# A change to a kernel

A Trainium2 kernel in raw Bass. Each change is traced through the code before it is run; then its result is given, and at the end why.

## The inputs

From the reference program:

~~~python
kernel_name = 'mk_conv_preact_d2_conv_nchw512_9b6a3e'
_drawn_inputs = setup_inputs
def setup_inputs(seed: int = 0):
    np.random.seed(seed)
    _w = jnp.asarray
    def _rec_inputs():
        import jax
        import jax.numpy as jnp
        _gk = jax.random.key(seed)
        x = -0.000125 + 0.9999 * jax.random.normal(jax.random.fold_in(_gk, 1), (16, 512, 64, 64), jnp.float32)
        return x
    x = _rec_inputs()
    def _L0_conv_setup():
        import jax, jax.numpy as jnp
        import numpy as np
        THRESHOLD = 0.625
        key = jax.random.key(seed)
        k1, k2 = jax.random.split(key)
        x = jax.random.normal(k1, (16, 512, 64, 64), dtype=jnp.float32)
        negative_dict = 0.02 * jax.random.truncated_normal(k2, -2.0, 2.0, (512, 512), dtype=jnp.float32)
        return {'x': x, 'negative_dict': negative_dict}
    _L0_conv_all = _L0_conv_setup()
    _L0_conv_in = {k: v for k, v in _L0_conv_all.items() if k in ('negative_dict', )}
    del _L0_conv_all
    def _L1_conv_setup():
        import jax, jax.numpy as jnp
        import numpy as np
        from jax import lax
        B, C, H, W = (32, 512, 56, 56)
        CO = 512
        EPS = 1e-05
        def binarize(x):
            xc = jnp.clip(x, -1.0, 1.0)
            return xc + lax.stop_gradient(jnp.sign(x) - xc)
        def batchnorm(y, g, b, m, v):
            inv = g * lax.rsqrt(v + EPS)
            return y * inv[None, :, None, None] + (b - m * inv)[None, :, None, None]
        key = jax.random.key(seed)
        ks = jax.random.split(key, 11)
        return {'x': jax.random.normal(ks[0], (B, C, H, W), dtype=jnp.float32), 'w_dw': jax.random.normal(ks[1], (C, 1, 3, 3), dtype=jnp.float32), 'w_pw': jax.random.normal(ks[2], (CO, C, 1, 1), dtype=jnp.float32), 'g1': jax.random.uniform(ks[3], (C,), dtype=jnp.float32), 'b1': jax.random.normal(ks[4], (C,), dtype=jnp.float32), 'm1': jax.random.normal(ks[5], (C,), dtype=jnp.float32), 'v1': jax.random.uniform(ks[6], (C,), dtype=jnp.float32), 'g2': jax.random.uniform(ks[7], (CO,), dtype=jnp.float32), 'b2': jax.random.normal(ks[8], (CO,), dtype=jnp.float32), 'm2': jax.random.normal(ks[9], (CO,), dtype=jnp.float32), 'v2': jax.random.uniform(ks[10], (CO,), dtype=jnp.float32)}
    _L1_conv_all = _L1_conv_setup()
    _L1_conv_in = {k: v for k, v in _L1_conv_all.items() if k in ('w_dw', 'w_pw', 'g1', 'b1', 'm1', 'v1', 'g2', 'b2', 'm2', 'v2', )}
    del _L1_conv_all
    return {
        "x": x,
        "L0_conv_negative_dict": _L0_conv_in["negative_dict"],
        "L1_conv_w_dw": _L1_conv_in["w_dw"],
        "L1_conv_w_pw": _L1_conv_in["w_pw"],
        "L1_conv_g1": _L1_conv_in["g1"],
        "L1_conv_b1": _L1_conv_in["b1"],
        "L1_conv_m1": _L1_conv_in["m1"],
        "L1_conv_v1": _L1_conv_in["v1"],
        "L1_conv_g2": _L1_conv_in["g2"],
        "L1_conv_b2": _L1_conv_in["b2"],
        "L1_conv_m2": _L1_conv_in["m2"],
        "L1_conv_v2": _L1_conv_in["v2"],
    }
def setup_inputs(seed=0):
    import zlib
    import numpy as np
    out = dict(_drawn_inputs(seed))
    spreads = {}
    factors = {'L1_conv_b2': 2.703}
    for name, (base, spread) in spreads.items():
        noise = np.random.default_rng([zlib.crc32(name.encode()), seed]).standard_normal(out[name].shape)
        drawn = base * np.exp(spread * noise) if base else spread * noise
        out[name] = jnp.asarray(drawn.astype(out[name].dtype))
    for name, factor in factors.items():
        out[name] = (out[name] * factor).astype(out[name].dtype)
    return out
~~~

## The kernel

This version passes the check below. Parts that the changes do not touch are left out, as marked.

~~~python
import concourse.bass as bass
from concourse import mybir
from contextlib import ExitStack
FP32 = mybir.dt.float32
FP16 = mybir.dt.float16
BF16 = mybir.dt.bfloat16
FP8 = mybir.dt.float8e4
U32 = mybir.dt.uint32
I32 = mybir.dt.int32
ALU = mybir.AluOpType
ACT = mybir.ActivationFunctionType
AX = mybir.AxisListType
P = 128
NI, C, H, W = 16, 512, 64, 64
PIX = H * W
KC = C // P
NB = 8
ROWS = H // NB
BP = PIX // NB
NT = BP // P
ND = 512
GROUP = C // 32
GN_EPS = 1e-5
BN_EPS = 1e-5
G_SCALE = 16.0
D_SCALE = 64.0
SQ_SCALE = 0.25
# ... lines 28 to 33 stand in the diff
    engine.wait_ge(sem, value)
def wait_apart(engine, begun, *waits):
    waits = [(sem, value if isinstance(value, int) else engine.to_reg(value)) for sem, value in waits]
    engine.wait_ge(begun, 1)
    for sem, value in waits:
        at_least(engine, sem, value)
def conv_net(nc, x, dic, w_dw, w_pwT, bn, out):
# ... lines 41 to 44 left out
    with ctx:
        def sb(name, shape, dt):
            return ctx.enter_context(nc.sbuf_tensor(name, shape, dt))
        def pb(name, shape, dt):
            return ctx.enter_context(nc.psum_tensor(name, shape, dt))
        def sem(name):
            return ctx.enter_context(nc.semaphore(name))
        X = sb("X", [P, 2, KC, PIX], FP32)
        g_ring = sb("g_ring", [P, 2, BP], FP32)
        g_hi = sb("g_hi", [P, 2, KC, BP], FP16)
        g_lo = sb("g_lo", [P, 2, KC, BP], FP16)
        sq_ring = sb("sq_ring", [P, 2, BP], FP32)
        sq_sum = sb("sq_sum", [P, BP], FP32)
        sq_hi = sb("sq_hi", [P, 2, BP], FP16)
# ... lines 59 to 72 stand in the diff
        top_at = sb("top_at", [P, 2, NT, 8], U32)
        n2 = sb("n2", [P, 2, NT], FP32)
        q_min = sb("q_min", [P, NT], FP32)
        taken = sb("taken", [P, NT], FP32)
# ... lines 77 to 84 left out
        var = sb("var", [P, KC], FP32)
# ... lines 86 to 93 left out
        neg_mean = sb("neg_mean", [P, KC], FP32)
# ... lines 95 to 97 left out
        bn_a = sb("bn_a", [P, 2, KC], FP32)
        bn_r = sb("bn_r", [P, 2, KC], FP32)
        bn_q = sb("bn_q", [P, 2, KC], FP32)
# ... lines 101 to 106 stand in the diff
        d_q = sb("d_q", [P, KC], FP32)
        d_s = sb("d_s", [P, KC], FP32)
        sim = [pb(f"sim{i}", [P, ND], FP32) for i in range(2)]
        back = pb("back", [P, BP], FP32)
        misc = pb("misc", [P, BP], FP32)
        dwp = [pb(f"dwp{i}", [P, BP], FP32) for i in range(2)]
        pwp = [pb(f"pwp{i}", [P, BP], FP32) for i in range(2)]
        dict_rows = rows[:, 0]
        unit_rows = rows[:, 1]
        pw_raw = X[:, 1, 0, 0:KC * C].rearrange("p (k n) -> p k n", k=KC)
        zero_row = g_ring[0:1, 0, :]
        loaded = [sem(f"loaded{b}") for b in range(NB)]
        stored = [sem(f"stored{b}") for b in range(NB)]
        const_in = sem("const_in")
        begun = sem("begun")
# ... lines 122 to 124 left out
        pool_setup = sem("pool_setup")
# ... lines 126 to 131 left out
        stat = sem("stat")
        stat_bn = sem("stat_bn")
        stat_mm = sem("stat_mm")
# ... lines 135 to 150 left out
        gsel_ok = sem("gsel_ok")
        sel_ok = sem("sel_ok")
        x1_ok = sem("x1_ok")
# ... lines 154 to 160 stand in the diff
        out_ok = sem("out_ok")
        def px(b):
# ... lines 163 to 194 stand in the diff
                period(p, 1, True)
                period(p + 1, 0, True)
            period(NI - 1, 1, False)
            period(NI, 0, False)
            for b in range(NB):
                sp.wait_ge(stored[b], 16 * NI)
        @block.gpsimd
        def _(pool):
            pool.memset(g_ring[:, 0, :], 0.0).then_inc(zero_ok, 1)
            pool.sem_inc(begun, 1)
            pool.memset(ident[:], 0.0).then_inc(id_ok, 1)
            pool.memset(group_mean[:], 1.0 / GROUP).then_inc(id_ok, 1)
            pool.memset(ones16[:], 1.0).then_inc(pool_setup, 1)
            pool.memset(plane[:], 0.0).then_inc(pool_setup, 1)
            pool.wait_ge(id_ok, 2)
            pool.affine_select(out=ident[:], in_=ident[:], compare_op=ALU.not_equal, fill=1.0, base=0,
                               pattern=[[-1, P]], channel_multiplier=1).then_inc(id_ok, 1)
            gv = group_mean[:].rearrange("p (a c) -> p a c", c=GROUP)
            pool.affine_select(out=gv, in_=gv, compare_op=ALU.is_ge, fill=0.0, base=0,
                               pattern=[[-GROUP, P // GROUP], [0, GROUP]],
# ... lines 215 to 220 stand in the diff
            def prepare(p, b):
                s = b % 2
                def add_squares(k):
                    pool.wait_ge(sq_ok, cnt(p, b, KC, k + 1))
                    at_least(pool, acc, cnt(p, b, 5, k - 1))
                    pool.tensor_tensor(sq_sum[:], sq_ring[:, 0] if k == 1 else sq_sum[:],
                                       sq_ring[:, k % 2], ALU.add).then_inc(acc, 1)
                for k in range(KC):
                    pool.wait_ge(g_ok, cnt(p, b, KC, k + 1))
                    pool.wait_ge(hi_ok, cnt(p, b, KC, k + 1))
                    pool.tensor_tensor(g_lo[:, s, k], g_ring[:, k % 2], g_hi[:, s, k],
                                       ALU.subtract).then_inc(lo_ok, 1)
# ... lines 233 to 236 left out
                wait_apart(pool, begun, (acc, cnt(p, b, 5, 3)))
                pool.tensor_copy(sq_hi[:, s], sq_sum[:]).then_inc(acc, 1)
                pool.wait_ge(acc, cnt(p, b, 5, 4))
                pool.tensor_tensor(sq_lo[:, s], sq_sum[:], sq_hi[:, s], ALU.subtract).then_inc(acc, 1)
            def gather(p, b):
                s = b % 2
                wait_apart(pool, begun, (pick, cnt(p, b, 4, 4)),
# ... lines 244 to 257 left out
            with pool.Fori(0, NI // 2 - 1) as pair:
                p = pair * 2 + 1
# ... lines 260 to 263 left out
        def _(act):
            a = nc.scalar
            act.wait_ge(const_in, 16 * 11)
            for k in range(KC):
                a.activation(X[:, 1, 1, px(k)], dict_rows[:, k], ACT.Square,
                             accum_out=d_n2[:, k:k + 1]).then_inc(act_setup, 1)
            a.activation(wds[:], wd[:], ACT.Sign).then_inc(act_setup, 1)
            a.activation(pw[:], pw_raw, ACT.Sign, saturate=False).then_inc(act_setup, 1)
# ... lines 272 to 278 left out
            def root_of_variance(p):
                act.wait_ge(stat, p * STAT_STEPS + 4)
                a.activation(root[:], var[:], ACT.Sqrt).then_inc(stat_root, 1)
            def high(p, half, b, k):
                s = b % 2
                at_least(act, sim_ok, cnt(p, b - 1, NT))
                a.activation(g_hi[:, s, k], X[:, half, k, px(b)], ACT.Identity,
                             bias=aff_g[:, 1, k:k + 1], scale=aff_g[:, 0, k:k + 1]).then_inc(hi_ok, 1)
            def square(p, half, b, k):
                if k >= 2:
                    act.wait_ge(acc, cnt(p, b, 5, 1))
                else:
                    at_least(act, acc, cnt(p, b - 1, 5, 3))
                a.activation(sq_ring[:, k % 2], X[:, half, k, px(b)], ACT.Square,
                             bias=aff_q[:, 1, k:k + 1], scale=aff_q[:, 0, k:k + 1]).then_inc(sq_ok, 1)
            def g_again(p, half, b, k):
# ... lines 295 to 332 stand in the diff
                        high(p, half, 0, k)
                        square(p, half, 0, k)
                for b in range(NB):
                    ahead = match and b + 1 < NB
                    for t in range(NT):
                        if ahead and t < 2:
                            high(p, half, b + 1, 2 * t)
                            high(p, half, b + 1, 2 * t + 1)
                        if ahead and t in (0, 2):
                            square(p, half, b + 1, t)
                            square(p, half, b + 1, t + 1)
                        if match:
# ... lines 345 to 370 stand in the diff
                p = pair * 2 + 1
                period(p, 1, True, True)
                period(p + 1, 0, True, True)
# ... lines 374 to 376 left out
        def _(dve):
# ... lines 378 to 380 left out
            v.tensor_scalar(bn_a[:], eps_in, BN_EPS, None, ALU.add).then_inc(dve_setup, 1)
# ... lines 382 to 384 left out
            def then(ins):
                steps[0] += 1
                ins.then_inc(own, 1)
                dve.wait_ge(own, steps[0])
            then(v.reciprocal(d_q[:], d_r[:]))
            then(v.tensor_tensor(d_q[:], d_n2[:], d_q[:], ALU.mult))
            then(v.tensor_tensor(d_s[:], d_q[:], d_r[:], ALU.add))
            then(v.reciprocal(d_s[:], d_s[:]))
            for k in range(KC):
                last = v.tensor_scalar(unit_rows[:, k], dict_rows[:, k], d_s[:, k:k + 1], 2 * D_SCALE,
                                       ALU.mult, ALU.mult)
            last.then_inc(dve_setup, 1)
            dve.wait_ge(act_roots, 2)
            then(v.reciprocal(bn_q[:], bn_r[:]))
            then(v.tensor_tensor(bn_q[:], bn_a[:], bn_q[:], ALU.mult))
            then(v.tensor_tensor(bn_s[:], bn_q[:], bn_r[:], ALU.add))
# ... lines 401 to 408 stand in the diff
                    last = v.tensor_scalar(diag[:, k, tap], ident16[:], wds[:, k, tap:tap + 1], None,
                                           ALU.mult, saturate=False)
            last.then_inc(dve_setup, 1)
            for k in range(KC):
                dve.wait_ge(act_split, k + 1)
                v.tensor_tensor(dT_lo[:, k], sim[k % 2][:], dT_hi[:, k], ALU.subtract).then_inc(dve_split, 1)
            dve.wait_ge(act_setup, KC + 2)
            v.memset(x_sums[:], 0.0).then_inc(dve_setup, 2)
            v.memset(q_min[:], 0.0).then_inc(out_ok, 2)
            def chunk_stats(p, half, b, k):
                wait_apart(dve, begun, (loaded[b], 16 * (p + 1)))
                v.bn_stats(bn6[:, k, b, :], X[:, half, k, px(b)]).then_inc(stat_bn, 1)
            def group_means(p):
                n = p * STAT_STEPS
                wait_apart(dve, begun, (stat_bn, NB * KC * (p + 1)))
                for k in range(KC):
                    ins = v.bn_aggr(mv[:, k, :], bn6[:, k, :, :])
                ins.then_inc(stat, 1)
            def group_spread(p):
                n = p * STAT_STEPS
                dve.wait_ge(stat, n + 1)
                dve.wait_ge(stat_mm, 2 * p + 1)
                v.tensor_copy(gm[:], misc[:, 0:KC])
                v.tensor_tensor(dev[:], mv[:, :, 0], misc[:, 0:KC], ALU.subtract).then_inc(stat, 1)
                dve.wait_ge(stat, n + 2)
                v.tensor_tensor(dev2[:], dev[:], dev[:], ALU.mult).then_inc(stat_own, 1)
                dve.wait_ge(stat_own, 4 * p + 1)
                v.tensor_tensor(spread[:], dev2[:], mv[:, :, 1], ALU.add).then_inc(stat, 1)
            def group_scale(p):
                n = p * STAT_STEPS
                dve.wait_ge(stat_mm, 2 * p + 2)
                v.tensor_scalar(var[:], misc[:, KC:2 * KC], GN_EPS, None, ALU.add).then_inc(stat, 1)
                dve.wait_ge(stat, n + 4)
                dve.wait_ge(stat_root, p + 1)
                v.reciprocal(quot[:], root[:]).then_inc(stat_own, 1)
                dve.wait_ge(stat_own, 4 * p + 2)
                v.tensor_tensor(quot[:], var[:], quot[:], ALU.mult).then_inc(stat, 1)
                dve.wait_ge(stat, n + 5)
                v.tensor_tensor(std[:], quot[:], root[:], ALU.add).then_inc(stat, 1)
                dve.wait_ge(stat, n + 6)
                v.reciprocal(dev[:], std[:]).then_inc(stat_own, 1)
                dve.wait_ge(stat_own, 4 * p + 3)
                v.tensor_scalar(aff[:, 0, :], dev[:], 2.0, None, ALU.mult).then_inc(stat, 1)
                dve.wait_ge(stat, n + 7)
                v.scalar_tensor_tensor(aff[:, 1, :], gm[:], -1.0, aff[:, 0, :], ALU.mult,
                                       ALU.mult).then_inc(stat_own, 1)
                dve.wait_ge(stat_own, 4 * p + 4)
                v.tensor_scalar(aff_g[:], aff[:], G_SCALE, None, ALU.mult).then_inc(stat, 1)
                v.tensor_scalar(aff_q[:], aff[:], SQ_SCALE, None, ALU.mult).then_inc(stat, 1)
                dve.wait_ge(stat, n + 9)
            def norm_chunk(p, half, b, k):
                at_least(dve, lo_ok, cnt(p, b, KC, k - 1))
                v.tensor_scalar(g_ring[:, k % 2], X[:, half, k, px(b)], gm[:, k:k + 1],
                                aff_g[:, 0, k:k + 1], ALU.subtract, ALU.mult).then_inc(g_ok, 1)
            def take_norm(p, b):
                dve.wait_ge(norm_ok, cnt(p, b, 1, 1))
                v.tensor_copy(n2[:, b % 2], misc[:, 0:NT]).then_inc(norm_used, 1)
            def top(p, b, t):
                wait_apart(dve, begun, (sim_ok, cnt(p, b, NT, t + 1)))
                v.max(tops[:, b % 2, t], sim[t % 2][:]).then_inc(top_ok, 1)
            def where(p, b, t):
                wait_apart(dve, begun, (top_ok, cnt(p, b, NT, t + 1)))
                v.max_index(top_at[:, b % 2, t], tops[:, b % 2, t], sim[t % 2][:]).then_inc(top_used, 1)
            def choose(p, b):
# ... lines 473 to 476 left out
                v.scalar_tensor_tensor(q_min[:], m, 0.0, m, ALU.min, ALU.mult).then_inc(pick, 1)
                dve.wait_ge(pick, cnt(p, b, 4, 1))
                v.scalar_tensor_tensor(taken[:], q_min[:], Q_FACTOR, n2[:, s], ALU.mult,
                                       ALU.is_lt).then_inc(pick, 1)
                dve.wait_ge(pick, cnt(p, b, 4, 2))
                v.tensor_scalar(kept[:, s], taken[:], -1.0, 1.0, ALU.mult, ALU.add).then_inc(pick, 1)
                v.scalar_tensor_tensor(row_at[:, s], top_at[:, s, :, 0], 1.0, taken[:], ALU.add,
                                       ALU.mult).then_inc(pick, 1)
            def keep(p, half, b, k):
                wait_apart(dve, begun, (kept_ok, cnt(p, b, 1, 1)),
                                       (gsel_ok, cnt(p, b, KC, k + 1)),
                                       (back_ok, cnt(p, b, KC, k + 1)))
                v.copy_predicated(back[:], misc[:].bitcast(I32), g_sel[:, k % 2]).then_inc(sel_ok, 1)
            def residual(p, half, b, k):
                dve.wait_ge(sel_ok, cnt(p, b, KC, k + 1))
# ... lines 492 to 525 stand in the diff
                        past, k = (b - 2, t + 1) if t < 3 else (b - 1, 0)
                        if match:
                            top(p, b, t)
                        if ahead:
                            norm_chunk(p, half, b + 1, 2 * t)
                        if match:
                            where(p, b, t)
                        if match and t == 3:
                            take_norm(p, b)
                            choose(p, b)
                        if ahead:
# ... lines 537 to 577 stand in the diff
                for k in range(KC):
                    chunk_stats(0, 0, b, k)
            period(0, 0, True, False, True)
            with dve.Fori(0, NI // 2 - 1) as pair:
                p = pair * 2 + 1
                period(p, 1, True, True, True)
                period(p + 1, 0, True, True, True)
            period(NI - 1, 1, True, True, False)
            period(NI, 0, False, True, False)
# ... lines 587 to 593 stand in the diff
                    pe.wait_ge(dve_split, k - 1)
                for n in range(KC):
                    last = t_.transpose(sim[k % 2][:, n * P:(n + 1) * P],
                                        unit_rows[:, n, k * P:(k + 1) * P], ident[:])
                last.then_inc(pe_setup, 1)
            pe.wait_ge(dve_split, KC)
            pe.wait_ge(dve_setup, 6)
            def means(p):
                pe.wait_ge(stat, p * STAT_STEPS + 1)
                t_.matmul(misc[:, 0:KC], group_mean[:], mv[:, :, 0], start=True,
                          stop=True).then_inc(stat_mm, 1)
            def spreads(p):
                pe.wait_ge(stat, p * STAT_STEPS + 3)
                t_.matmul(misc[:, KC:2 * KC], group_mean[:], spread[:], start=True,
                          stop=True).then_inc(stat_mm, 1)
            def norms(p, b):
                s = b % 2
                pe.wait_ge(acc, cnt(p, b, 5, 5))
                at_least(pe, sel_ok, cnt(p, b - 1, KC))
                if b == 0:
                    pe.wait_ge(stat, p * STAT_STEPS + 4)
                for t in range(NT):
                    px_t = slice(t * P, (t + 1) * P)
                    t_.matmul(misc[:, t:t + 1], sq_hi[:, s, px_t], ones16[:], start=True, stop=False)
                    last = t_.matmul(misc[:, t:t + 1], sq_lo[:, s, px_t], ones16[:], start=False,
                                     stop=True)
                last.then_inc(norm_ok, 1)
            def products(p, b, t):
# ... lines 622 to 625 left out
                at_least(pe, top_used, cnt(p, b, NT, t - 1))
                px_t = slice(t * P, (t + 1) * P)
                for k in range(KC):
                    t_.matmul(sim[t % 2][:], g_hi[:, s, k, px_t], dT_hi[:, k], start=(k == 0), stop=False)
                    t_.matmul(sim[t % 2][:], g_hi[:, s, k, px_t], dT_lo[:, k], start=False, stop=False)
                    last = t_.matmul(sim[t % 2][:], g_lo[:, s, k, px_t], dT_hi[:, k], start=False,
                                     stop=(k == KC - 1))
                last.then_inc(sim_ok, 1)
            def spread_kept(p, b):
                s = b % 2
                pe.wait_ge(pick, cnt(p, b, 4, 3))
                at_least(pe, sel_ok, cnt(p, b, KC))
                pe.wait_ge(norm_used, cnt(p, min(b + 1, NB - 1), 1, 1))
                for t in range(NT):
                    last = t_.matmul(misc[:, t * P:(t + 1) * P],
                                     kept[:, s, t:t + 1].to_broadcast([P, P]), ident16[:],
                                     start=True, stop=True)
                last.then_inc(kept_ok, 1)
            def transpose_back(p, b, k):
                s = b % 2
                if k == 0:
                    spread_kept(p, b)
                    pe.wait_ge(gathered[s], p * (16 * NT * NB // 2) + 16 * NT * (b // 2 + 1))
                at_least(pe, x1_ok, cnt(p, b, KC, k))
                for t in range(NT):
                    last = t_.transpose(back[:, t * P:(t + 1) * P], rows[:, s, t, k * P:(k + 1) * P],
                                        ident[:])
                last.then_inc(back_ok, 1)
            def stream_mean(p):
# ... lines 655 to 689 stand in the diff
                        past, k = (b - 2, t + 1) if t < 3 else (b - 1, 0)
                        if match:
# ... lines 692 to 716 stand in the diff
                period(p, True, True)
                period(p + 1, True, True)
            period(NI - 1, True, True)
            period(NI, False, True)
def kernel(**inputs):
# ... lines 722 to 727 left out
    for name, value in inputs.items():
# ... lines 729 to 731 left out
        elif a.shape == (C,):
# ... lines 733 to 737 left out
    out = nc.dram_tensor("out_0", (NI, C, H, W), FP32, kind="ExternalOutput").ap()
# ... lines 739 to 743 left out
~~~

## The check

Each version is built for the chip and then run in the instruction-level simulator with its race detector on. The run must end, and the outputs must be finite and agree with the reference within bounds. A version can fail by a data race, a semaphore race, a deadlock, NaN or inf, wrong values, a read of memory that it has not written, or a refusal by the build. The simulator fills memory that was never written with NaN and refuses most reads of bytes that still belong to an earlier tile. The race detector takes semaphore waits and drains, with what follows from them, as order. Queue order serves between TensorE's matmuls and transposes, except in the row-tile case below; on another engine it does not order a compute instruction's write after an earlier compute instruction's read, whatever the distance. It also counts as data races, when nothing orders them, two engines on one PSUM bank and 32-partition quadrant, reads included; two matmuls from different row tiles of one tiling mode into one bank and quadrant; and two Pool instructions in which different Q7 cores both read or both write the same 16 partitions, the cores being counted from each operand's start partition. A wait on an engine's compute instruction covers its earlier compute instructions. Most reads of SBUF or PSUM bytes last written under another tensor's name are refused, padding included.

## Change 1, to the kernel above

~~~diff
--- before.py
+++ after.py
@@ -28,6 +28,18 @@
 SIM_LIMIT = 1.0 - 2.0 * 0.625
 Q_FACTOR = SQ_SCALE ** 2 / (SIM_LIMIT * G_SCALE * D_SCALE) ** 2
 STAT_STEPS = 9
+NU = NB // 2
+HR = H // 2
+BASE = 64.0
+ROUND = 1.5 * 2 ** 23 * BASE
+CS = NU * KC
+HEAD, TAIL = 6, 12
+ORDER = [u + h * NU for u in range(NU) for h in range(2)]
+BODY = {(0, 1): 6, (1, 1): 7, (2, 1): 8, (4, 1): 9, (5, 1): 10, (6, 1): 11}
+STATS = {(1, 0): 0, (1, 2): 1, (2, 0): 2, (2, 2): 3, (3, 0): 4, (3, 2): 5, (4, 0): 6, (4, 2): 7,
+         (6, 0): 8, (6, 2): 9, (7, 0): 10, (7, 2): 11}
+TAIL_BACK = [[(NB - 2, 1)], [(NB - 2, 2)], [(NB - 2, 3)], [(NB - 1, 0)], [(NB - 1, 1)], [(NB - 1, 2)],
+             [(NB - 1, 3)]]
 def at_least(engine, sem, value):
     if isinstance(value, int) and value <= 0:
         return
@@ -59,14 +71,19 @@
         sq_lo = sb("sq_lo", [P, 2, BP], FP16)
         g_sel = sb("g_sel", [P, 2, BP], FP32)
         rows = sb("rows", [P, 2, NT, C], FP32)
-        plane = sb("plane", [P, KC, H + 2, W + 2], FP8)
-        mid = sb("mid", [P, 2, KC, BP], FP8)
+        plane = sb("plane", [P, KC, ROWS + 2, W + 2], BF16)
+        seam = sb("seam", [P, KC, W], BF16)
+        halves = sb("halves", [P, 2, 2, ROWS + 1, W], FP8)
+        edge = sb("edge", [P, KC, W], FP8)
+        lower = sb("lower", [P, 2, BP], BF16)
+        mid = sb("mid", [P, 2, KC, 2, BP], FP8)
         dT_hi = sb("dT_hi", [P, KC, ND], FP16)
         dT_lo = sb("dT_lo", [P, KC, ND], FP16)
         pw = sb("pw", [P, KC, C], FP8)
         diag = sb("diag", [P, KC, 9, P], FP8)
         ident = sb("ident", [P, P], FP32)
         ident16 = sb("ident16", [P, P], BF16)
+        minus16 = sb("minus16", [P, P], BF16)
         group_mean = sb("group_mean", [P, P], FP32)
         ones16 = sb("ones16", [P, 1], FP16)
         tops = sb("tops", [P, 2, NT, 8], FP32)
@@ -101,6 +118,7 @@
         bn_s = sb("bn_s", [P, 2, KC], FP32)
         bn_i = sb("bn_i", [P, 2, KC], FP32)
         bn_m = sb("bn_m", [P, 2, KC], FP32)
+        bn_lower = sb("bn_lower", [P, KC], FP32)
         bn_b = sb("bn_b", [P, 2, KC], FP32)
         d_n2 = sb("d_n2", [P, KC], FP32)
         d_r = sb("d_r", [P, KC], FP32)
@@ -154,7 +172,11 @@
         mean_step = sem("mean_step")
         mean_mm = sem("mean_mm")
         sign_ok = sem("sign_ok")
+        pack_ok = sem("pack_ok")
+        carried = sem("carried")
         dw_ok = sem("dw_ok")
+        lower_ok = sem("lower_ok")
+        upper_ok = sem("upper_ok")
         mid_ok = sem("mid_ok")
         pw_ok = sem("pw_ok")
         y_ok = sem("y_ok")
@@ -163,32 +185,40 @@
             return slice(b * BP, (b + 1) * BP)
         def cnt(p, b, per, i=0):
             return p * (NB * per) + (b * per + i)
+        def rows_of(u):
+            return (u * ROWS + (u > 0), min((u + 1) * ROWS + 1, HR))
+        def plane_rows(u, k, r0, r1):
+            top = u * ROWS - 1
+            return plane[:, k, r0 - top:r1 - top, 1:1 + W]
         block = ctx.enter_context(nc.Block())
         @block.sync
         def _(sp):
             def load(p, half, b):
                 sp.dma_start(X[:, half, :, px(b)], x_v[p, :, :, px(b)]).then_inc(loaded[b], 16)
-            def store(p, half, b):
-                at_least(sp, out_ok, 2 + cnt(p, b, KC, KC))
+            def store(p, half, u, h):
+                b = u + h * NU
+                sp.wait_ge(out_ok, 2 + p * (2 * CS) + (2 * KC * u + KC * (h + 1)))
                 sp.dma_start(o_v[p, :, :, px(b)], X[:, half, :, px(b)]).then_inc(stored[b], 16)
             def period(p, half, more):
-                for b in range(NB):
-                    store(p - 1, 1 - half, b)
-                    if more:
-                        at_least(sp, stored[b], 16 * p)
-                        load(p + 1, 1 - half, b)
-            for b in range(NB):
-                load(0, 0, b)
+                for u in range(NU):
+                    store(p - 1, 1 - half, u, 0)
+                    store(p - 1, 1 - half, u, 1)
+                    for b in (u, u + NU):
+                        if more:
+                            at_least(sp, stored[b], 16 * p)
+                            load(p + 1, 1 - half, b)
             sp.dma_start(dict_rows, dic.rearrange("(k n) c -> n k c", n=P)).then_inc(const_in, 16)
             sp.dma_start(pw_raw, w_pwT.rearrange("(k c) n -> c k n", c=P)).then_inc(const_in, 16)
             sp.dma_start(wd[:], w_dw.rearrange("(k c) o i j -> c k (o i j)", c=P)).then_inc(const_in, 16)
             for i, v in enumerate(bn):
                 sp.dma_start(bnv[:, i, :], v).then_inc(const_in, 16)
+            for b in range(NB):
+                load(0, 0, b)
             sp.dma_start(table[1:ND + 1, :], dic).then_inc(table_in, 16)
             sp.wait_ge(zero_ok, 1)
             sp.dma_start(table[0:1, :], zero_row).then_inc(table_in, 16)
             sp.wait_ge(dve_setup, 6)
-            for b in range(NB):
+            for b in ORDER:
                 load(1, 1, b)
             with sp.Fori(0, NI // 2 - 1) as pair:
                 p = pair * 2 + 1
@@ -215,6 +245,7 @@
                                channel_multiplier=1).then_inc(id_ok, 1)
             pool.wait_ge(id_ok, 4)
             pool.tensor_copy(ident16[:], ident[:]).then_inc(pool_setup, 1)
+            pool.tensor_scalar(minus16[:], ident[:], -1.0, None, ALU.mult).then_inc(pool_setup, 1)
             pool.affine_select(out=gv, in_=gv, compare_op=ALU.is_ge, fill=0.0, base=GROUP - 1,
                                pattern=[[GROUP, P // GROUP], [0, GROUP]],
                                channel_multiplier=-1).then_inc(pool_setup, 1)
@@ -295,38 +326,52 @@
                 at_least(act, sel_ok, cnt(p, b, KC, k - 1))
                 a.activation(g_sel[:, k % 2], X[:, half, k, px(b)], ACT.Identity,
                              bias=aff[:, 1, k:k + 1], scale=aff[:, 0, k:k + 1]).then_inc(gsel_ok, 1)
-            def signs(q, half, b, k):
-                wait_apart(act, begun, (mean_step, 2 * q + 2 if b == 0 and k == 0 else 0))
-                a.activation(plane[:, k, 1 + b * ROWS:1 + (b + 1) * ROWS, 1:1 + W],
-                             X[:, half, k, px(b)].rearrange("p (h w) -> p h w", w=W),
-                             ACT.Sign, bias=neg_mean[:, k:k + 1], scale=1.0,
-                             saturate=False).then_inc(sign_ok, 1)
-            def mids(q, b, k):
-                wait_apart(act, begun, (dw_ok, cnt(q, b, KC, k + 1)),
-                                       (pw_ok, cnt(q, b - 1, KC) if b >= 2 else 0))
-                a.activation(mid[:, b % 2, k], dwp[k % 2][:], ACT.Sign, bias=bn_b[:, 0, k:k + 1],
-                             scale=bn_i[:, 0, k:k + 1], saturate=False).then_inc(mid_ok, 1)
-            def second_norm(q, b, k):
-                act.wait_ge(pw_ok, cnt(q, b, KC, k + 1))
-                a.activation(pwp[k % 2][:], pwp[k % 2][:], ACT.Identity, bias=bn_b[:, 1, k:k + 1],
-                             scale=bn_i[:, 1, k:k + 1]).then_inc(y_ok, 1)
-            def after_taps(q, i):
-                mids(q, i // KC, i % KC)
-                if i >= KC:
-                    second_norm(q, i // KC - 1, i % KC)
+            def signs(q, half, i):
+                u, k = i // KC, i % KC
+                r0, r1 = rows_of(u)
+                wait_apart(act, begun,
+                           (mean_step, 2 * q + 2 if i == 0 else 0),
+                           (pack_ok, q * CS + i - 1 if i >= 2 else 0))
+                norm = dict(func=ACT.Sign, bias=neg_mean[:, k:k + 1], scale=1.0, saturate=False)
+                if u == 0:
+                    a.activation(edge[:, k], X[:, half, k, (HR - 1) * W:HR * W], **norm)
+                for h in range(2):
+                    ins = a.activation(
+                        halves[:, i % 2, h, 0:r1 - r0],
+                        X[:, half, k, (h * HR + r0) * W:(h * HR + r1) * W].rearrange("p (r w) -> p r w", w=W),
+                        **norm)
+                ins.then_inc(sign_ok, 1)
+            def mids(q, i, h):
+                u, k = i // KC, i % KC
+                wait_apart(act, begun,
+                           (lower_ok if h else upper_ok, q * CS + i + 1),
+                           (pw_ok, q * 2 * CS + 2 * KC * (u - 1) if u >= 2 else 0))
+                a.activation(mid[:, u % 2, k, h], lower[:, i % 2] if h else dwp[i % 2][:], ACT.Sign,
+                             bias=bn_b[:, 0, k:k + 1],
+                             scale=bn_lower[:, k:k + 1] if h else bn_i[:, 0, k:k + 1],
+                             saturate=False).then_inc(mid_ok, 1)
+            def second_norm(q, u, m):
+                n = m % KC
+                act.wait_ge(pw_ok, q * 2 * CS + (2 * KC * u + m + 1))
+                a.activation(pwp[m % 2][:], pwp[m % 2][:], ACT.Identity, bias=bn_b[:, 1, n:n + 1],
+                             scale=bn_i[:, 1, n:n + 1]).then_inc(y_ok, 1)
+            def conv_step(q, old, i):
+                u, k = i // KC, i % KC
+                if i + 1 < CS:
+                    signs(q, old, i + 1)
+                mids(q, i, 1)
+                if u:
+                    second_norm(q, u - 1, 2 * k)
+                mids(q, i, 0)
+                if u:
+                    second_norm(q, u - 1, 2 * k + 1)
             def period(p, half, match, conv):
                 q, old = p - 1, 1 - half
-                if conv:
-                    for i in range(KC):
-                        after_taps(q, i)
-                        signs(q, old, 2, i)
-                    for k in range(KC):
-                        if match and k == 3:
-                            root_of_variance(p)
-                        after_taps(q, KC + k)
-                        signs(q, old, 3, k)
-                elif match:
-                    root_of_variance(p)
+                for i in range(HEAD):
+                    if match and i == HEAD - 1:
+                        root_of_variance(p)
+                    if conv:
+                        conv_step(q, old, i)
                 if match:
                     act.wait_ge(stat, p * STAT_STEPS + 9)
                     for k in range(KC):
@@ -345,26 +390,23 @@
                             past, k = (b - 2, t + 2) if t < 2 else (b - 1, t - 2)
                             if past >= 0:
                                 g_again(p, half, past, k)
-                        if conv and t % 2:
-                            after_taps(q, 2 * KC + 2 * b + t // 2)
-                        if conv and t == 2:
-                            signs(q, old, 4 + b // 2, 2 * (b % 2))
-                            signs(q, old, 4 + b // 2, 2 * (b % 2) + 1)
-                for i in range(2 * KC):
-                    if match and i < KC:
-                        g_again(p, half, NB - 2 + i // 2, (i + 2) % KC)
-                    if conv:
-                        after_taps(q, (NB - 2) * KC + i)
-                    if match and KC <= i < KC + 2:
-                        g_again(p, half, NB - 1, i - 2)
+                        if conv and (b, t) in BODY:
+                            conv_step(q, old, BODY[b, t])
+                ahead = [pair for back in TAIL_BACK[1:] for pair in back] + [None]
+                for n in range(len(TAIL_BACK)):
+                    if match and ahead[n]:
+                        g_again(p, half, *ahead[n])
+                    if conv and TAIL + n < CS:
+                        conv_step(q, old, TAIL + n)
+                    elif conv:
+                        second_norm(q, NU - 1, 2 * (TAIL + n - CS))
+                        second_norm(q, NU - 1, 2 * (TAIL + n - CS) + 1)
                 if conv:
-                    for k in range(KC):
-                        second_norm(q, NB - 1, k)
+                    second_norm(q, NU - 1, 2 * KC - 2)
+                    second_norm(q, NU - 1, 2 * KC - 1)
                 if match:
-                    for k in range(KC):
-                        signs(p, half, 0, k)
-                        signs(p, half, 1, k)
-            act.wait_ge(pool_setup, 4)
+                    signs(p, half, 0)
+            act.wait_ge(pool_setup, 5)
             act.wait_ge(dve_setup, 5)
             period(0, 0, True, False)
             with act.Fori(0, NI // 2 - 1) as pair:
@@ -401,8 +443,9 @@
             then(v.reciprocal(bn_s[:], bn_s[:]))
             then(v.scalar_tensor_tensor(bn_i[:], bnv[:, 0:5:4, :], 2.0, bn_s[:], ALU.mult, ALU.mult))
             then(v.tensor_tensor(bn_m[:], bnv[:, 2:7:4, :], bn_i[:], ALU.mult))
+            v.tensor_scalar(bn_lower[:], bn_i[:, 0, :], 1.0 / BASE, None, ALU.mult)
             v.tensor_tensor(bn_b[:], bnv[:, 1:6:4, :], bn_m[:], ALU.subtract).then_inc(dve_setup, 1)
-            dve.wait_ge(pool_setup, 4)
+            dve.wait_ge(pool_setup, 5)
             dve.wait_ge(act_setup, KC + 1)
             for k in range(KC):
                 for tap in range(9):
@@ -492,34 +535,65 @@
                 xv = X[:, half, k, px(b)]
                 v.scalar_tensor_tensor(xv, back[:], 1.0, xv, ALU.mult, ALU.add,
                                        accum_out=x_sums[:, k, b:b + 1]).then_inc(x1_ok, 1)
-            def finish(q, half, b, k):
-                dve.wait_ge(y_ok, cnt(q, b, KC, k + 1))
-                xv = X[:, half, k, px(b)]
-                v.tensor_tensor(xv, pwp[k % 2][:], xv, ALU.add).then_inc(out_ok, 1)
+            def pack(q, i):
+                u, k = i // KC, i % KC
+                r0, r1 = rows_of(u)
+                up, low = halves[:, i % 2, 0, 0:r1 - r0], halves[:, i % 2, 1, 0:r1 - r0]
+                wait_apart(dve, begun, (sign_ok, q * CS + i + 1))
+                if u == 0:
+                    v.tensor_scalar(plane_rows(0, k, -1, 0), edge[:, k:k + 1], BASE, None, ALU.mult)
+                    v.tensor_scalar(seam[:, k:k + 1], low[:, 0:1], 1.0, None, ALU.mult)
+                else:
+                    dve.wait_ge(carried, q * (CS - KC) + (i - KC + 1))
+                if u == NU - 1:
+                    dve.wait_ge(pack_ok, q * CS + k + 1)
+                    v.tensor_scalar(plane_rows(u, k, HR, HR + 1), seam[:, k:k + 1], 1.0, None, ALU.mult)
+                v.scalar_tensor_tensor(plane_rows(u, k, r0, r1), low, BASE, up, ALU.mult,
+                                       ALU.add).then_inc(pack_ok, 1)
+            def carry(i):
+                k = i % KC
+                v.tensor_scalar(plane[:, k, 0:2], plane[:, k, ROWS:ROWS + 2], 1.0, None,
+                                ALU.mult).then_inc(carried, 1)
+            def round_lower(q, i):
+                dve.wait_ge(dw_ok, q * CS + i + 1)
+                if i >= 2:
+                    dve.wait_ge(mid_ok, 2 * (q * CS + i - 1))
+                v.tensor_scalar(lower[:, i % 2], dwp[i % 2][:], ROUND, ROUND, ALU.add,
+                                ALU.subtract).then_inc(lower_ok, 1)
+                if i < CS - KC:
+                    carry(i)
+            def finish(q, half, u, m):
+                dve.wait_ge(y_ok, q * 2 * CS + (2 * KC * u + m + 1))
+                xv = X[:, half, m % KC, px(u + m // KC * NU)]
+                v.tensor_tensor(xv, pwp[m % 2][:], xv, ALU.add).then_inc(out_ok, 1)
+            def conv_step(q, old, i):
+                u, k = i // KC, i % KC
+                round_lower(q, i)
+                if i + 1 < CS:
+                    pack(q, i + 1)
+                if u:
+                    finish(q, old, u - 1, 2 * k)
+                    finish(q, old, u - 1, 2 * k + 1)
+            def numbered_stats(p, half, n):
+                chunk_stats(p, half, ORDER[n // KC], n % KC)
             def period(p, half, match, conv, stats):
                 q, old = p - 1, 1 - half
-                if match and conv:
-                    for b in (NB - 2, NB - 1):
-                        for k in range(KC):
-                            chunk_stats(p, half, b, k)
-                if match:
-                    group_means(p)
                 if conv:
-                    finish(q, old, 0, 0)
-                if match:
-                    group_spread(p)
-                if conv:
-                    finish(q, old, 0, 1)
-                    finish(q, old, 0, 2)
+                    pack(q, 0)
+                for i in range(HEAD):
+                    if conv:
+                        conv_step(q, old, i)
+                    if match and conv and i < 3:
+                        for n in range(5 * KC + i * KC, 6 * KC + i * KC):
+                            numbered_stats(p, half, n)
+                    if match and i == 2:
+                        group_means(p)
+                    if match and i == 3:
+                        group_spread(p)
                 if match:
                     group_scale(p)
-                    norm_chunk(p, half, 0, 0)
-                    norm_chunk(p, half, 0, 1)
-                if conv:
-                    finish(q, old, 0, 3)
-                if match:
-                    norm_chunk(p, half, 0, 2)
-                    norm_chunk(p, half, 0, 3)
+                    for k in range(KC):
+                        norm_chunk(p, half, 0, k)
                 for b in range(NB):
                     for t in range(NT):
                         ahead = match and b + 1 < NB and t < 2
@@ -537,41 +611,47 @@
                             norm_chunk(p, half, b + 1, 2 * t + 1)
                         if match and past >= 0:
                             keep(p, half, past, k)
-                        if conv and t % 2:
-                            i = KC + 2 * b + t // 2
-                            finish(q, old, i // KC, i % KC)
-                        if stats and t % 2 == 0 and b:
-                            i = 2 * (b - 1) + t // 2
-                            chunk_stats(p + 1, old, i // KC, i % KC)
+                        if conv and (b, t) in BODY:
+                            conv_step(q, old, BODY[b, t])
+                        if stats and (b, t) in STATS:
+                            numbered_stats(p + 1, old, STATS[b, t])
                         if match and past >= 0:
                             residual(p, half, past, k)
-                for i in range(2 * KC):
-                    past, k = (NB - 2, i + 1) if i < KC - 1 else (NB - 1, i - KC)
-                    if match and i != KC - 1:
-                        keep(p, half, past, k)
-                    if conv:
-                        finish(q, old, NB - 3 + i // KC, i % KC)
-                    if match and i != KC - 1:
-                        residual(p, half, past, k)
-                    if stats and i < 6:
-                        n = 3 * KC + 2 + i
-                        chunk_stats(p + 1, old, n // KC, n % KC)
+                for n, back_now in enumerate(TAIL_BACK):
+                    if match:
+                        for past, k in back_now:
+                            keep(p, half, past, k)
+                    if conv and TAIL + n < CS:
+                        round_lower(q, TAIL + n)
+                    if match:
+                        for past, k in back_now:
+                            residual(p, half, past, k)
+                    if conv and TAIL + n < CS:
+                        if TAIL + n + 1 < CS:
+                            pack(q, TAIL + n + 1)
+                        finish(q, old, NU - 2, 2 * n)
+                        finish(q, old, NU - 2, 2 * n + 1)
+                    elif conv:
+                        finish(q, old, NU - 1, 2 * (TAIL + n - CS))
+                        finish(q, old, NU - 1, 2 * (TAIL + n - CS) + 1)
+                    if stats and n in (1, 2):
+                        numbered_stats(p + 1, old, 3 * KC + 2 * (n - 1))
+                        numbered_stats(p + 1, old, 3 * KC + 2 * (n - 1) + 1)
                 if match:
                     dve.wait_ge(x1_ok, cnt(p, NB, KC))
-                    at_least(dve, sign_ok, NB * KC * p)
+                    at_least(dve, sign_ok, CS * p)
                     v.reduce_sum(x_sum[:], x_sums[:], AX.X).then_inc(mean_step, 1)
                 if conv:
-                    for k in range(KC - 1):
-                        finish(q, old, NB - 1, k)
+                    finish(q, old, NU - 1, 2 * KC - 2)
                 if match:
                     dve.wait_ge(mean_mm, p + 1)
                     v.tensor_scalar(neg_mean[:], misc[:, 0:KC], -1.0 / PIX, None,
                                     ALU.mult).then_inc(mean_step, 1)
                 if conv:
-                    finish(q, old, NB - 1, KC - 1)
+                    finish(q, old, NU - 1, 2 * KC - 1)
                 if stats:
-                    for k in range(KC):
-                        chunk_stats(p + 1, old, NB - 3, k)
+                    for n in range(4 * KC, 5 * KC):
+                        numbered_stats(p + 1, old, n)
             stat_own = sem("stat_own")
             dve.wait_ge(table_in, 32)
             for b in range(NB):
@@ -587,7 +667,7 @@
         @block.tensor
         def _(pe):
             t_ = nc.tensor
-            pe.wait_ge(pool_setup, 4)
+            pe.wait_ge(pool_setup, 5)
             pe.wait_ge(dve_setup, 2)
             for k in range(KC):
                 if k >= 2:
@@ -655,35 +735,44 @@
                 pe.wait_ge(mean_step, 2 * p + 1)
                 t_.matmul(misc[:, 0:KC], group_mean[:], x_sum[:], start=True,
                           stop=True).then_inc(mean_mm, 1)
-            def depthwise(q, b, k):
-                needed = 2 * (k + 1) if b == 0 else min((b + 1) * KC + k + 1, NB * KC)
-                wait_apart(pe, begun, (sign_ok, q * NB * KC + needed),
-                                      (mid_ok, cnt(q, b, KC, k - 1) if b or k >= 2 else 0))
+            def depthwise(q, i):
+                k = i % KC
+                wait_apart(pe, begun,
+                           (pack_ok, q * CS + i + 1),
+                           (mid_ok, 2 * (q * CS + i - 1) if i >= 2 else 0))
                 for tap in range(9):
                     dy, dx = tap // 3, tap % 3
-                    last = t_.matmul(dwp[k % 2][:], diag[:, k, tap],
-                                     plane[:, k, b * ROWS + dy:b * ROWS + dy + ROWS, dx:dx + W],
+                    last = t_.matmul(dwp[i % 2][:], diag[:, k, tap],
+                                     plane[:, k, dy:dy + ROWS, dx:dx + W],
                                      start=(tap == 0), stop=(tap == 8))
                 last.then_inc(dw_ok, 1)
-            def pointwise(q, b, n):
-                wait_apart(pe, begun, (mid_ok, cnt(q, b, KC, KC) if n == 0 else 0),
-                                      (out_ok, cnt(q, b, KC, n + 1)))
+            def take_lower_off(q, i):
+                pe.wait_ge(lower_ok, q * CS + i + 1)
+                t_.matmul(dwp[i % 2][:], minus16[:], lower[:, i % 2], start=False, stop=True,
+                          skip_group_check=True).then_inc(upper_ok, 1)
+            def pointwise(q, u, m):
+                n = m % KC
+                wait_apart(pe, begun, (mid_ok, 2 * (q * CS + KC * (u + 1)) if m == 0 else 0),
+                                      (out_ok, q * 2 * CS + (2 * KC * u + m + 1)))
                 for k in range(KC):
-                    last = t_.matmul(pwp[n % 2][:], pw[:, k, n * P:(n + 1) * P], mid[:, b % 2, k],
-                                     start=(k == 0), stop=(k == KC - 1))
+                    last = t_.matmul(pwp[m % 2][:], pw[:, k, n * P:(n + 1) * P],
+                                     mid[:, u % 2, k, m // KC], start=(k == 0), stop=(k == KC - 1))
                 last.then_inc(pw_ok, 1)
-            def taps(q, i):
-                depthwise(q, i // KC, i % KC)
-                if i >= KC:
-                    pointwise(q, i // KC - 1, i % KC)
+            def conv_step(q, i):
+                u, k = i // KC, i % KC
+                depthwise(q, i)
+                if u:
+                    pointwise(q, u - 1, 2 * k)
+                    pointwise(q, u - 1, 2 * k + 1)
+                take_lower_off(q, i)
             def period(p, match, conv):
                 q = p - 1
-                for i in range(2 * KC):
+                for i in range(HEAD):
                     if conv:
-                        taps(q, i)
-                    if match and i == KC:
+                        conv_step(q, i)
+                    if match and i == 3:
                         means(p)
-                    if match and i == KC + 1:
+                    if match and i == 4:
                         spreads(p)
                 for b in range(NB):
                     for t in range(NT):
@@ -692,25 +781,25 @@
                             products(p, b, t)
                         if match and t == 3:
                             norms(p, b)
-                        if conv and t % 2:
-                            taps(q, 2 * KC + 2 * b + t // 2)
                         if match and past >= 0:
                             transpose_back(p, past, k)
-                for i in range(2 * KC):
-                    if conv:
-                        taps(q, (NB - 2) * KC + i)
-                    if match and i != KC - 1:
-                        if i < KC:
-                            transpose_back(p, NB - 2, i + 1)
-                        else:
-                            transpose_back(p, NB - 1, i - KC)
+                        if conv and (b, t) in BODY:
+                            conv_step(q, BODY[b, t])
+                for n, back_now in enumerate(TAIL_BACK):
+                    if match:
+                        for past, k in back_now:
+                            transpose_back(p, past, k)
+                    if conv and TAIL + n < CS:
+                        conv_step(q, TAIL + n)
+                    elif conv:
+                        pointwise(q, NU - 1, 2 * (TAIL + n - CS))
+                        pointwise(q, NU - 1, 2 * (TAIL + n - CS) + 1)
                 if conv:
-                    for n in range(KC - 1):
-                        pointwise(q, NB - 1, n)
+                    pointwise(q, NU - 1, 2 * KC - 2)
                 if match:
                     stream_mean(p)
                 if conv:
-                    pointwise(q, NB - 1, KC - 1)
+                    pointwise(q, NU - 1, 2 * KC - 1)
             period(0, True, False)
             with pe.Fori(0, NI // 2 - 1) as pair:
                 p = pair * 2 + 1
~~~

### Trace

1. Hunks, in order.
 - Constants: `NU`=4, `HR`=32, `CS`=16, `HEAD`=6, `TAIL`=12, plus tables `ORDER`, `BODY`, `STATS`, `TAIL_BACK`.
 - Buffers: `plane` becomes a 10-row BF16 window. `seam`, `halves`, `edge`, `lower`, `minus16` and `bn_lower` are new. `mid` gains a half axis.
 - Semaphores: `pack_ok`, `carried`, `lower_ok`, `upper_ok`.
 - SP: `store` counts by (u, h). `period` issues two stores, then two loads. The image-0 loads now follow the constant loads.
 - Pool: `minus16`, with one more `pool_setup` increment.
 - ACT: `signs`, `mids`, `second_norm`, `conv_step` and a new interleave.
 - DVE: `bn_lower`, `pack`, `carry`, `round_lower`, `finish`, and statistics by `STATS`.
 - PE: `depthwise` on the window, `take_lower_off`, `pointwise` by m, and a new interleave.

2. Does `pool_setup` reach 5? The increments are `ones16`, `plane`, `ident16`, `minus16` and the last `affine_select`: five. The three printed waits now ask for 5, so this closes. `minus16` reads `ident` after `pool.wait_ge(id_ok, 4)`.

3. Row geometry. `rows_of` gives u=0: 0..8, u=1: 9..16, u=2: 17..24, u=3: 25..31, so at most nine rows, which is the size of `halves`. In the window, `top` is -1, 7, 15, 23. For u=0 the data fills indices 1..9 and index 0 takes `edge`·64, the upper neighbour of the lower half. For u=1 `carry` moves indices 8,9 (rows 7,8) to 0,1, and data fills 2..9. For u=3 data fills 2..8 and index 9 takes `seam`, row 32, for the upper half only. The side columns stay zero from the memset, and `carry` copies zeros. The geometry is right.

4. Arithmetic. A packed element is ±64±1 at most, exact in BF16. A tap sum is 64L+U with |U| ≤ 9. `ROUND` = 1.5·2^29 has an fp32 spacing of 64, so `ROUND, ROUND, ALU.add, ALU.subtract` leaves 64L, exact in BF16 for |L| ≤ 9. `bn_lower` is `bn_i`/64, an exact power-of-two scaling. `take_lower_off` accumulates with `start=False` onto set bits. The Trainium skill's PSUM page says that `last_mm` changes nothing, so -64L is added and U remains. Other groups use other banks. The values hold.

5. Is `dwp[i % 2]` touched by two engines at once? DVE waits `dw_ok`, PE waits `lower_ok` before its subtraction, ACT waits `upper_ok`, and the next `depthwise` waits `mid_ok` at 2·(q·CS+i-1), that is, both mids of i-2. The chain is whole. `round_lower` uses the same count before rewriting `lower`, and the h=0 mid already followed the PE read.

6. Plane reuse: `pack(i)` for u>0 waits `carried`, whose instruction follows the `dw_ok` wait of i-4. For u=0 of the next image, DVE has already waited on `dw_ok` for steps 12..15 of the last. `halves` is rewritten by ACT only after `pack_ok` covers i-2, and for i=0 after `mean_step`, which follows every earlier pack. No race here.

7. Does `finish` overwrite X that `signs` still needs? Finishes of u-1 begin in step 4u and wait `y_ok`, which ACT raises after signs through index 4u+1. Every row of block u-1 in both halves was read by signs of u-2 and u-1, and row 31 by u=0. This closes on ACT's increments covering earlier ACT work.

8. Cycles inside one conv step. PE: `depthwise(i)`, two pointwise products, `take_lower_off(i)`. ACT: signs(i+1), lower mid, norm, upper mid, norm. DVE: `round_lower(i)`, pack(i+1), two finishes. The product 2k+1 needs `out_ok` for 2k-1, finished one step earlier. The product 2k at k=0 needs mids through i-1, which need `take_lower_off(i-1)`, issued earlier. These four engines advance by themselves.

9. Now SP against DVE. `period` in SP, trip u=0, issues in its queue:
 `store(p - 1, 1 - half, u, 0)`
 `store(p - 1, 1 - half, u, 1)`
 then `for b in (u, u + NU)` with `load(p + 1, 1 - half, b)`.
 Take p=1, so the stores belong to image 0. The first store waits `out_ok` ≥ 2 + 0 + 4 = 6. The second, with h=1, waits `out_ok` ≥ 2 + 8 = 10. The load of image 2 into block 0 stands behind both.

10. When does DVE raise `out_ok` to 10? The setup memset of `q_min` gives 2. `conv_step` finishes `2 * k` and `2 * k + 1` of u-1. Step 4 finishes m=0,1, step 5 m=2,3, step 6 m=4,5, step 7 m=6,7. `range(HEAD)` runs steps 0..5, leaving `out_ok` = 6. `BODY[(0, 1)]` is step 6, giving 8. `BODY[(1, 1)]` is step 7, giving 10. So 10 arrives at (b,t) = (1,1).

11. What does DVE need before (1,1)? `STATS[(1, 0)]` is 0, so at (1,0) it runs `numbered_stats(p + 1, old, 0)`, which is `chunk_stats(2, old, ORDER[0], 0)` with `ORDER[0]` = 0. Its wait is `(loaded[b], 16 * (p + 1))` with p=2: `loaded[0]` ≥ 48. Image 0 gave 16 and `load(1, 1, b)` another 16, so it holds 32. The third 16 is the load behind SP's second store.

12. Can anything else break this? The finishes are only in DVE's own stream, in program order, so step 7 cannot pass (1,0). The printed SP stream is the only place that loads image 2, and no earlier load covers it. `period(p, 1, True, True, True)` sets both `stats` and `conv` on the first loop trip. DVE waits for `loaded[0]`=48, SP waits for `out_ok`=10, and `out_ok` stays at 8. The cycle is closed on every schedule.

13. Period 0 does not meet it: its statistics for image 1 use the loads issued before the loop, which wait only on `dve_setup`.

14. Remaining places, briefly. `TAIL_BACK` has seven entries and follows (6,0); ACT's list runs one ahead, matching its body. Statistics 0..11, 12..15, 16..19 and 20..31 cover all 32 chunks. The FP8 stationary `diag` against the BF16 moving `plane` is a new operand pair; the Trainium skill does not say whether mixing is refused, and nothing printed shows a refusal.

15. Weighing: the data flow, the arithmetic and the PSUM order hold as traced. One fault is certain: at period 1, (1,0), DVE waits on a load queued behind a store that needs a finish DVE issues only at (1,1). A build refusal over mixed matmul types is a small remaining possibility. The forecast is a deadlock.

Verdict before the run: it deadlocks (chance of passing: 4 in 100).

### Result

The version deadlocked.

~~~text
DeadlockException: Deadlock detected!
simulate(): machine quiescent with 6 timeline(s) still parked — deadlock:
  Core 0: DVE waits for ACT, ACT waits for DVE.
  The program has branches, so an instruction said to be still to come may never run.
  Core 0: DVE is stuck at I-5212 (RegisterAlu, just before kernel.py:551): sign_ok (Sem153) is 6 and must be >= 7. ACT I-2226 (Activation, kernel.py:339) adds 1 on each pass of its loop, and ACT is stuck in that loop at I-2308; 62 more instructions would add to it.
  Core 0: ACT is stuck at I-2308 (Activation, kernel.py:312): stat (Sem128) is 12 and must be >= 13. DVE I-5134 (BNStatsAggregate, kernel.py:468) adds 1 on each pass of its loop, and DVE is stuck in that loop at I-5212; 26 more instructions would add to it.
  Core 0: PL is stuck at I-728 (EventSemaphore, just before kernel.py:262): g_ok (Sem132) is 32 and must be >= 33. DVE I-5265 (TensorScalarPtr, kernel.py:504) would add 1, but comes 26 instructions after I-5212, where DVE is stuck; 95 more instructions would add to it.
  Core 0: SP is stuck at I-13629 (FusedRegOps, just before kernel.py:201): out_ok (Sem162) is 4 and must be >= 6. DVE I-5196 (TensorTensor, kernel.py:568) adds 1 on each pass of its loop, and DVE is stuck in that loop at I-5212; 127 more instructions would add to it.
  Core 0: PE is stuck at I-9349 (EventSemaphore, just before kernel.py:709): hi_ok (Sem133) is 32 and must be >= 36. ACT I-2337 (Activation, kernel.py:316) would add 1, but comes 15 instructions after I-2308, where ACT is stuck; 95 more instructions would add to it.
~~~

## Trying a fix

DVE wants `sign_ok` 7 and holds 6: this is `pack(0, 6)`, called in DVE `conv_step` 5. ACT adds the seventh in its own step 5 through `signs(q, old, 6)`, but ACT stands before that step in `root_of_variance(1)`, at `stat` 12 of 13. The thirteenth comes from `group_scale`, which DVE runs only after `range(HEAD)`. The line `if match and i == HEAD - 1:` ahead of ACT's `conv_step` set this off. The root has to follow ACT's step 5; moving `group_scale` earlier would disturb more. SP's `out_ok` 4 of 6 is only a consequence, yet the separate cycle of steps 9 to 12 remains behind it: block 0's load stands after the store needing `out_ok` 10. Each load has to follow its own block's store.

~~~diff
--- before.py
+++ after.py
@@ -202,7 +202,7 @@
             def period(p, half, more):
                 for u in range(NU):
-                    store(p - 1, 1 - half, u, 0)
-                    store(p - 1, 1 - half, u, 1)
-                    for b in (u, u + NU):
+                    for h in range(2):
+                        b = u + h * NU
+                        store(p - 1, 1 - half, u, h)
                         if more:
                             at_least(sp, stored[b], 16 * p)
@@ -369,8 +369,8 @@
                 q, old = p - 1, 1 - half
                 for i in range(HEAD):
-                    if match and i == HEAD - 1:
-                        root_of_variance(p)
                     if conv:
                         conv_step(q, old, i)
+                if match:
+                    root_of_variance(p)
                 if match:
                     act.wait_ge(stat, p * STAT_STEPS + 9)
~~~

ACT now issues its whole step 5, `signs` 6 and both `second_norm` calls included, before it waits for `stat` 13, so DVE can leave step 5 and reach `group_scale`. Block 0's load needs `out_ok` 6, reached after step 5, before the statistics at (1,0); block 4 needs 10, reached at (1,1), before (3,0); block 1 needs 14, reached at (4,1), before (6,0). Later blocks also fit. The remaining risk is a race or wrong values in the body and tail. Chance of passing: 82 in 100.

The patched version passed the check.

The run confirms that the patched version ends with right values in the simulator; it was not run on a chip. Both cycles are cured, though neither hunk was run alone. "The root has to follow ACT's step 5" is too strong: writing `var` before DVE's step 5, after `spreads(p)`, would also serve. "Each load has to follow its own block's store", read as directly after it, is too strong as well: in the paired order only the loads of blocks 0 and 1 come too late, and moving the statistics of those blocks to (1,1) and (6,1) or later would also break that cycle. Given up are the root's place ahead of that step and the paired stores before the loads.

## Why change 1 failed

Each engine runs its stream in order, so two waits close a cycle when each needs an increment queued behind the other; the code and the message give this. Before the change the root at `k == 3` came after `second_norm(q, 0, 0)` to `second_norm(q, 0, 2)`, all that DVE's finishes needed before `group_scale(p)`. A chip would hang too, since the semaphore counts are the same (not run).

The trace in hindsight. The forecast was right, but by a wrong cause: the run stops earlier. Steps 9 to 12 decided the forecast, not the run.

Step 8, "These four engines advance by themselves", is false of the full streams: it left out `root_of_variance(p)` before ACT's step 5 and `group_scale(p)` after DVE's loop. It also walked three engines, not four.

Step 10, "leaving `out_ok` = 6", is false of this run: step 5's finishes follow the blocked `pack(q, 6)`, so it stays 4. Step 12, "`out_ok` stays at 8", is false likewise, and so is its "DVE waits for `loaded[0]`=48, SP waits for `out_ok`=10": DVE waits for `sign_ok` and SP for `out_ok` 6.

Step 15's "One fault is certain: at period 1, (1,0)" is false as a forecast of where the run stops: DVE never gets there. That second cycle does follow from the printed lines once the first is removed, though no run showed it alone.

Step 13's "wait only on `dve_setup`" is not exact: SP's wait for `zero_ok` stands before those loads too, which changes nothing in its conclusion.

Step 14's doubt over FP8 with BF16 is settled: the failing version was built and the patched version passed.

To carry over. When interleaved work is regrouped across engines, walk each engine's stream to every wait, including one-off waits such as a statistics step inserted in a convolution loop, and check that its producer is not queued, directly or through another engine, behind a wait on work the waiting engine issues later.
